# Rotated tile order for the sparse graph layers, a 30-slot gather ring with shared prefetch distances, and a GpSimd running sum in place of a PSUM accumulation

A Trainium2 kernel in raw Bass, reviewed for correctness before it was run.

## The reference

~~~python
import numpy as np
import jax
import jax.numpy as jnp
def _softmax(x, axis=-1):
    return jax.nn.softmax(x, axis=axis)
def _gelu(x):
    return jax.nn.gelu(x, approximate=True)
def _silu(x):
    return jax.nn.silu(x)
def _sigmoid(x):
    return jax.nn.sigmoid(x)
def _layernorm(x, axis=-1, eps=1e-05):
    m = jnp.mean(x, axis=axis, keepdims=True)
    v = jnp.var(x, axis=axis, keepdims=True)
    return (x - m) / jnp.sqrt(v + eps)
def _scatter_add(tgt, idx, src, axis=0):
    return tgt.at[idx].add(src)
def _segment_sum(src, seg, n):
    return jax.ops.segment_sum(src, seg, n)
kernel_name = 'mk_adj_preln_d2_adj_r2_9f16a1'
def setup_inputs(seed: int=0):
    np.random.seed(seed)
    _w = jnp.asarray
    def _rec_inputs():
        import jax
        import jax.numpy as jnp
        _gk = jax.random.key(seed)
        x = -0.0002928 + 1 * jax.random.normal(jax.random.fold_in(_gk, 1), (2048, 512), jnp.float32)
        _a = jax.random.bernoulli(jax.random.fold_in(_gk, 2), 0.000976562, (2048, 2048))
        _af = _a.astype(jnp.float32)
        adj = _af
        return (x, adj)
    x, adj = _rec_inputs()
    def _L0_gnn_setup():
        import jax, jax.numpy as jnp
        import numpy as np
        N = 2048
        D_IN = 512
        H = 16
        DH = D_IN // H
        ALPHA = 0.2
        MASK_VAL = -65500.0
        key = jax.random.key(seed)
        ks = jax.random.split(key, 7)
        x = jax.random.normal(ks[0], (N, D_IN), dtype=jnp.float32)
        adj = jax.random.randint(ks[1], (N, N), 0, 2).astype(jnp.float32)
        s = 1.0 / np.sqrt(D_IN)
        W_seq = jax.random.normal(ks[2], (D_IN, D_IN), dtype=jnp.float32) * s
        a1 = jax.random.normal(ks[3], (DH,), dtype=jnp.float32) / np.sqrt(DH)
        a2 = jax.random.normal(ks[4], (DH,), dtype=jnp.float32) / np.sqrt(DH)
        W_out = jax.random.normal(ks[5], (D_IN, D_IN), dtype=jnp.float32) * s
        b_out = jax.random.normal(ks[6], (D_IN,), dtype=jnp.float32) * 0.01
        return {'x': x, 'adj': adj, 'W_seq': W_seq, 'a1': a1, 'a2': a2, 'W_out': W_out, 'b_out': b_out}
    _L0_gnn_all = _L0_gnn_setup()
    _L0_gnn_in = {k: v for k, v in _L0_gnn_all.items() if k in ('W_seq', 'a1', 'a2', 'W_out', 'b_out')}
    del _L0_gnn_all
    def _L1_gnn_setup():
        import jax, jax.numpy as jnp
        import numpy as np
        import math
        SENT_DIM = 512
        N_SENT = 2048
        key = jax.random.key(seed)
        ks = jax.random.split(key, 8)
        D = SENT_DIM
        s = 1.0 / math.sqrt(D)
        return {'sent_embed': jax.random.normal(ks[0], (N_SENT, D), dtype=jnp.float32), 'adj_tensor': jax.random.randint(ks[1], (N_SENT, N_SENT), 0, 2).astype(jnp.float32), 'W_q': jax.random.uniform(ks[2], (D, D), jnp.float32, -s, s), 'b_q': jax.random.uniform(ks[3], (D,), jnp.float32, -s, s), 'W_k': jax.random.uniform(ks[4], (D, D), jnp.float32, -s, s), 'b_k': jax.random.uniform(ks[5], (D,), jnp.float32, -s, s), 'W_v': jax.random.uniform(ks[6], (D, D), jnp.float32, -s, s), 'b_v': jax.random.uniform(ks[7], (D,), jnp.float32, -s, s)}
    _L1_gnn_all = _L1_gnn_setup()
    _L1_gnn_in = {k: v for k, v in _L1_gnn_all.items() if k in ('W_q', 'b_q', 'W_k', 'b_k', 'W_v', 'b_v')}
    del _L1_gnn_all
    return {'x': x, 'adj': adj, 'L0_gnn_W_seq': _L0_gnn_in['W_seq'], 'L0_gnn_a1': _L0_gnn_in['a1'], 'L0_gnn_a2': _L0_gnn_in['a2'], 'L0_gnn_W_out': _L0_gnn_in['W_out'], 'L0_gnn_b_out': _L0_gnn_in['b_out'], 'L1_gnn_W_q': _L1_gnn_in['W_q'], 'L1_gnn_b_q': _L1_gnn_in['b_q'], 'L1_gnn_W_k': _L1_gnn_in['W_k'], 'L1_gnn_b_k': _L1_gnn_in['b_k'], 'L1_gnn_W_v': _L1_gnn_in['W_v'], 'L1_gnn_b_v': _L1_gnn_in['b_v']}
def reference(x, adj, L0_gnn_W_seq, L0_gnn_a1, L0_gnn_a2, L0_gnn_W_out, L0_gnn_b_out, L1_gnn_W_q, L1_gnn_b_q, L1_gnn_W_k, L1_gnn_b_k, L1_gnn_W_v, L1_gnn_b_v):
    import jax
    import jax.numpy as jnp
    def _L0_gnn_ref(x, adj, W_seq, a1, a2, W_out, b_out):
        import jax, jax.numpy as jnp
        import numpy as np
        N = 2048
        D_IN = 512
        H = 16
        DH = D_IN // H
        ALPHA = 0.2
        MASK_VAL = -65500.0
        seq = (x @ W_seq).reshape(N, H, DH)
        score1 = jnp.einsum('nhd,d->hn', seq, a1)
        score2 = jnp.einsum('nhd,d->hn', seq, a2)
        scores = score1[:, :, None] + score2[:, None, :]
        scores = jax.nn.leaky_relu(scores, negative_slope=ALPHA)
        scores = scores + (1.0 - adj)[None, :, :] * MASK_VAL
        attn = jax.nn.softmax(scores, axis=-1)
        hidden = jnp.einsum('hij,jhd->ihd', attn, seq).reshape(N, D_IN)
        hidden = hidden @ W_out + b_out
        return jax.nn.elu(hidden)
    def _L1_gnn_ref(sent_embed, adj_tensor, W_q, b_q, W_k, b_k, W_v, b_v):
        import jax, jax.numpy as jnp
        import numpy as np
        import math
        SENT_DIM = 512
        N_SENT = 2048
        q = sent_embed @ W_q.T + b_q
        k = sent_embed @ W_k.T + b_k
        v = sent_embed @ W_v.T + b_v
        scale = 1.0 / math.sqrt(sent_embed.shape[-1])
        z = scale * (q @ k.T)
        spare_z = z * adj_tensor
        spare_z = jnp.where(spare_z == 0.0, jnp.asarray(-10000.0, spare_z.dtype), spare_z)
        attn = jax.nn.softmax(spare_z, axis=1)
        out = attn @ v
        return jax.nn.relu(out)
    h = jnp.maximum(_layernorm(x, axis=-1), 0.0)
    x = x + _L0_gnn_ref(h, adj, L0_gnn_W_seq, L0_gnn_a1, L0_gnn_a2, L0_gnn_W_out, L0_gnn_b_out)
    h = jnp.maximum(_layernorm(x, axis=-1), 0.0)
    x = x + _L1_gnn_ref(h, adj, L1_gnn_W_q, L1_gnn_b_q, L1_gnn_W_k, L1_gnn_b_k, L1_gnn_W_v, L1_gnn_b_v)
    return x
_drawn_inputs = setup_inputs
def setup_inputs(seed=0):
    import zlib
    import numpy as np
    out = dict(_drawn_inputs(seed))
    spreads = {}
    factors = {'L0_gnn_b_out': 6.891,
     'L1_gnn_W_q': 5.975,
     'L1_gnn_b_q': 38.86,
     'L1_gnn_W_k': 6.163,
     'L1_gnn_b_k': 64.0,
     'L1_gnn_b_v': 3.703}
    for name, (base, spread) in spreads.items():
        noise = np.random.default_rng([zlib.crc32(name.encode()), seed]).standard_normal(out[name].shape)
        drawn = base * np.exp(spread * noise) if base else spread * noise
        out[name] = jnp.asarray(drawn.astype(out[name].dtype))
    for name, factor in factors.items():
        out[name] = (out[name] * factor).astype(out[name].dtype)
    return out
~~~

## The kernel before

This version passed the check below.

Parts that the change does not touch are left out, as marked.

~~~python
from contextlib import ExitStack
import concourse.bass as bass
from concourse import mybir
ALU = mybir.AluOpType
ACT = mybir.ActivationFunctionType
AX_X = mybir.AxisListType.X
F32 = mybir.dt.float32
I32 = mybir.dt.int32
U32 = mybir.dt.uint32
P = 128
N = 2048
D = 512
T = N // P
C = D // P
H = 16
DH = D // H
SX = D + 2 * H
EPS = 1e-5
ALPHA = 0.2
MASK = 65500.0
SCALE = float(D) ** -0.5
RING = 4
SG = D + H
TOP = 8
SLOT_TILES = [15, 11, 6, 3, 2, 1, 1, 1]
SLOTS = [sum(n > t for n in SLOT_TILES) for t in range(T)]
FIRST_SLOT = [sum(SLOTS[:t]) for t in range(T + 1)]
NSLOT = FIRST_SLOT[T]
REUSE = FIRST_SLOT[6]
LONE0 = 13
LONE = T - LONE0
LN = LONE * P
RUNS = []
for _t in range(T):
    if RUNS and RUNS[-1][2] == SLOTS[_t]:
        RUNS[-1][1] += 1
    else:
        RUNS.append([_t, 1, SLOTS[_t]])
RUNS = [r for r in RUNS if r[2]]
W2 = 2 * (DH + 1)
PAY = TOP + 2 + H
FAR = 1e30
LIMIT = 1e4
def build(nc, x, adj, w_seq_d, a1_d, a2_d, w_out_d, b_out_d, wq_d, bq_d, wk_d, bk_d, wv_d, bv_d, out):
    ctx = ExitStack()
    with ctx:
        def sb(name, shape, dt=F32, stack=ctx):
            return stack.enter_context(nc.sbuf_tensor(name, shape, dt))
        def sem(name):
            return ctx.enter_context(nc.semaphore(name))
        psum = ctx.enter_context(nc.psum_tensor("psum", [P, 8, 512], F32))
        bank = [psum[:, i, :] for i in range(8)]
        s2t_dram = nc.dram_tensor("s2t_dram", [H, N], F32, kind="Internal").ap()
        seq_dram = nc.dram_tensor("seq_dram", [N, SG], F32, kind="Internal").ap()
        record_dram = nc.dram_tensor("record_dram", [N, PAY], U32, kind="Internal").ap()
        h1_dram = nc.dram_tensor("h1_dram", [N, D], F32, kind="Internal").ap()
        s1t_dram = nc.dram_tensor("s1t_dram", [H, LN], F32, kind="Internal").ap()
        ident = sb("ident", [P, P])
        ones = sb("ones", [P, 512])
        w_seq = sb("w_seq", [P, C, D])
        w_out = sb("w_out", [P, C, D])
# ... lines 62 to 116 left out
        with block:
# ... lines 118 to 130 left out
            def _(pool):
                pool.memset(ones[:, :], 1.0).then_inc(const_ready, 1)
                pool.memset(ident[:, :], 0.0).then_inc(id_set, 1)
                pool.wait_ge(id_set, 1)
# ... lines 135 to 138 left out
                pool.iota(slot_no[:, :], pattern=[[1, TOP]], base=0, channel_multiplier=0,
                          allow_small_or_imprecise_dtypes=True).then_inc(id_set, 1)
                for t in range(T):
                    pool.wait_ge(var_ready, t + 1)
# ... lines 143 to 195 left out
            def _(dve):
# ... lines 197 to 214 left out
                def ln(t, b):
# ... lines 216 to 219 left out
                    step(dve.bn_aggr(mv[:, b, :], stats[:, b, :]))
                    dve.tensor_scalar(veps[:, b:b + 1], mv[:, b, 1:2], EPS, None, ALU.add).then_inc(var_ready, 1)
                def ln_bias(t, b):
                    dve.wait_ge(rstd_ready, t + 1)
# ... lines 224 to 275 left out
        PADT = 8
# ... lines 277 to 291 left out
        MASKS = len(SLOT_TILES) + 7
        block = nc.Block()
        with block:
            @block.gpsimd
            def _(pool):
                pool.memset(before[:, :], 0.0).then_inc(pool_step, 1)
                pool.iota(classes[:, :, :], pattern=[[1, TOP + 1], [0, T]], base=0, channel_multiplier=0,
                          allow_small_or_imprecise_dtypes=True).then_inc(masks_ready, 1)
                pool.wait_ge(pool_step, 1)
                pool.affine_select(out=before[:, :], in_=before[:, :], compare_op=ALU.is_ge, fill=1.0,
                                   base=0, pattern=[[-1, P]], channel_multiplier=1).then_inc(masks_ready, 1)
                for s, tiles in enumerate(SLOT_TILES):
                    pool.memset(caps[:, s:s + 1], float(tiles * P)).then_inc(masks_ready, 1)
                for a in scan:
                    pool.memset(a[:, :, :], 0.0).then_inc(masks_ready, 1)
# ... lines 307 to 310 left out
            def _(dve):
# ... lines 312 to 321 left out
                dve.tensor_reduce(max_h[:, :], seq_all[:, :, D:D + H].rearrange("p t h -> p h t"), AX_X, ALU.max).then_inc(max_ready, 1)
                step(dve.tensor_tensor(tmp[:, :, 0:TOP], values, values, ALU.mult))
                step(dve.tensor_tensor(tmp[:, :, 0:TOP], tmp[:, :, 0:TOP], values, ALU.not_equal))
                step(dve.tensor_reduce(bad[:, 0:1], tmp[:, :, 0:TOP], mybir.AxisListType.XY, ALU.add))
                step(dve.tensor_tensor(tmp[:, :, 0], square[:, :], deg[:, :], ALU.not_equal))
                step(dve.tensor_reduce(bad[:, 1:2], tmp[:, :, 0], AX_X, ALU.add))
                step(dve.tensor_tensor(tmp[:, :, :], seq_all[:, :, D:SX], seq_all[:, :, D:SX], ALU.mult))
                step(dve.tensor_scalar(tmp[:, :, :], tmp[:, :, :], LIMIT * LIMIT, None, ALU.is_gt))
                step(dve.tensor_reduce(bad[:, 2:3], tmp[:, :, :], mybir.AxisListType.XY, ALU.add))
                dve.wait_ge(rank_mm, 1)
                step(dve.tensor_copy(scan[0][:, :, PADT:], bank[5][:, 0:(TOP + 1) * T].rearrange("p (c t) -> p c t", t=T)))
                for k, d in enumerate((1, 2, 4, 8)):
                    a, b = scan[k % 2], scan[1 - k % 2]
                    step(dve.tensor_tensor(b[:, :, PADT:], a[:, :, PADT:], a[:, :, PADT - d:PADT + T - d], ALU.add))
                step(dve.tensor_copy(above[0][:, 0:TOP + 1], scan[0][:, :, PADT + T - 1]))
                for k, d in enumerate((1, 2, 4, 8)):
                    a, b = above[k % 2], above[1 - k % 2]
                    step(dve.tensor_tensor(b[:, 0:TOP + 1], a[:, 0:TOP + 1], a[:, d:d + TOP + 1], ALU.add))
                more = above[0][:, 1:TOP + 2]
                step(dve.tensor_tensor(tmp[:, 0, 0:TOP], more[:, 0:TOP], caps[:, :], ALU.is_gt))
                step(dve.tensor_scalar(tmp[:, 0, TOP:TOP + 1], more[:, 0:1], float(LONE0 * P), None, ALU.is_lt))
                step(dve.tensor_reduce(bad[:, 3:4], tmp[:, 0, 0:TOP + 1], AX_X, ALU.add))
                step(dve.tensor_reduce(tmp[:, 1, 0:1], bad[:, :], AX_X, ALU.add))
                dve.tensor_copy(bad[:, 0:1], tmp[:, 1, 0:1]).then_inc(bad_ready, 1)
                dve.wait_ge(rank_mm, 2)
                step(dve.tensor_tensor(place[:, :, :], scan[0][:, :, PADT - 1:PADT + T - 1],
                                       bank[6][:, 0:(TOP + 1) * T].rearrange("p (c t) -> p c t", t=T), ALU.add))
                step(dve.tensor_tensor(place[:, :, :], place[:, :, :], more.unsqueeze(2).to_broadcast([P, TOP + 1, T]), ALU.add))
                step(dve.tensor_tensor(place[:, :, :], place[:, :, :], hot[:, :, :], ALU.mult))
                step(dve.tensor_reduce(rank_f[:, :], place[:, :, :].rearrange("p c t -> p t c"), AX_X, ALU.add))
# ... lines 352 to 356 left out
                step(dve.tensor_reduce(max_t[:, :], bank[7][0:H, 0:P], AX_X, ALU.max))
                dve.tensor_scalar(diag[:, :], ident[0:H, 0:H], max_t[:, :], None, ALU.mult).then_inc(diag_ready, 1)
                dve.wait_ge(bad_mm, 1)
                dve.tensor_scalar(flag[:, :], bank[7][0:1, 128:129], 0.0, None, ALU.is_equal).then_inc(prep, 1)
                dve.wait_ge(max_mm, 1)
                step(dve.tensor_copy(s2_max[:, :], bank[7][:, 256:256 + H]))
                dve.tensor_tensor(b_exp[:, :, :], seq_all[:, :, D:D + H], s2_max[:, :].unsqueeze(1).to_broadcast([P, T, H]),
                                  ALU.subtract).then_inc(shift_ready, 1)
                dve.tensor_scalar(neg_s2[:, :, :], seq_all[:, :, D:D + H], -1.0, None, ALU.mult).then_inc(prep, 1)
            @block.tensor
            def _(pe):
                pe.wait_ge(hot_ready, 1)
                pe.matmul(bank[5][:, 0:(TOP + 1) * T], ones[:, 0:P], hot[:, :, :].rearrange("p c t -> p (c t)")).then_inc(rank_mm, 1)
                pe.wait_ge(masks_ready, 2)
                pe.matmul(bank[6][:, 0:(TOP + 1) * T], before[:, :], hot[:, :, :].rearrange("p c t -> p (c t)")).then_inc(rank_mm, 1)
# ... lines 372 to 380 left out
                pe.wait_ge(bad_ready, 1)
                pe.matmul(bank[7][:, 128:129], ones[:, 0:P], bad[:, 0:1]).then_inc(bad_mm, 1)
                pe.wait_ge(prep, 1)
                pe.matmul(bank[7][:, 256:256 + H], ones[0:H, 0:P], diag[:, :]).then_inc(max_mm, 1)
                for m in range(C):
                    pe.wait_ge(setup_copied, m + 1)
# ... lines 387 to 436 left out
def sparse_layers(nc, v):
# ... lines 438 to 443 left out
    with ctx:
        def sb(name, shape, dt=F32, stack=ctx):
            return stack.enter_context(nc.sbuf_tensor("s_" + name, shape, dt))
        def sem(name):
            return ctx.enter_context(nc.semaphore("s_" + name))
# ... lines 449 to 478 left out
        s2_col = [sb(f"s2_col{i}", [P, T], stack=lone_ctx) for i in range(2)]
        ev = sb("ev", [P, LONE + 1, W2], stack=lone_ctx)
        bt = sb("bt", [P, LONE, DH + 1], stack=lone_ctx)
        dt_ = sb("dt", [P, LONE, DH + 1], stack=lone_ctx)
        rec = sb("rec", [P, LONE, 1], stack=lone_ctx)
        block = nc.Block()
        with block:
            @block.gpsimd
            def _(pool):
                for t in range(T):
                    pool.indirect_dma_start(record_dram[:, :], bass.IndirectOffsetOnAxis(rank[:, t:t + 1], 0),
                                            record[:, t, :], None).then_inc(rec_stored, 16)
                pool.memset(ones_b[:, :], 1.0).then_inc(ones_set, 1)
                pool.wait_ge(tab_loaded, 16)
                for t in range(T):
                    pool.indirect_dma_start(x1[:, t, :], None, x[:, :],
                                            bass.IndirectOffsetOnAxis(own[:, t, :], 0)).then_inc(x_got, 16)
            @block.sync
            def _(sp):
                sp.wait_ge(rec_stored, T * 16)
                sp.dma_start(tab[:, :, :], record_dram.rearrange("(t p) c -> p t c", p=P)).then_inc(tab_loaded, 16)
                sp.wait_ge(s1_copied, 1)
                sp.dma_start(s1t_dram, s1t[:, :]).then_inc(s1_stored, 16)
                sp.wait_ge(s1_stored, 16)
                sp.dma_start(s1_bc[:, :, :].rearrange("p h n -> p (h n)"),
                             s1t_dram.rearrange("h n -> (h n)").partition_broadcast(P)).then_inc(s1_loaded, 16)
                sp.wait_ge(s1_loaded, 16)
            @block.tensor
            def _(pe):
                pe.wait_ge(tab_loaded, 16)
                for k in range(LONE):
                    last = pe.transpose(bank[0][0:H, k * P:(k + 1) * P], s1_rank[:, LONE0 + k, :], ident[:, :])
                last.then_inc(s1_tr, 1)
            @block.vector
            def _(dve):
                step = chain(dve, prep_step)
                dve.wait_ge(tab_loaded, 16)
                step(dve.tensor_tensor(a_fac[:, :, :], s1_rank[:, LONE0:T, :],
                                       s2_max[:, :].unsqueeze(1).to_broadcast([P, LONE, H]), ALU.add))
                step(dve.tensor_scalar(c_fac[:, :, :], a_fac[:, :, :], ALPHA - 1.0, 0.0, ALU.mult, ALU.min))
                dve.tensor_scalar(a_fac[:, :, :], a_fac[:, :, :], 1.0 - ALPHA, 0.0, ALU.mult, ALU.min).then_inc(fac_ready, 1)
                dve.wait_ge(s1_tr, 1)
                dve.tensor_copy(s1t[:, :], bank[0][0:H, 0:LN]).then_inc(s1_copied, 1)
                step(dve.tensor_tensor(valid[:, :, :], degree.unsqueeze(2).to_broadcast([P, T, TOP]),
                                       slot_no[:, :].unsqueeze(1).to_broadcast([P, T, TOP]), ALU.is_gt))
                dve.tensor_scalar(pen[:, :, :], valid[:, :, :], 1.0, FAR, ALU.subtract, ALU.mult)
                step(dve.tensor_scalar(has[:, :], degree, 1.0, None, ALU.min))
                dve.tensor_scalar(has_not[:, :], has[:, :], -1.0, 1.0, ALU.mult, ALU.add)
                dve.tensor_scalar(others[:, :], degree, -1.0, float(N), ALU.mult, ALU.add)
            @block.scalar
            def _(act):
                act.wait_ge(fac_ready, 1)
                act.activation(a_fac[:, :, :], a_fac[:, :, :], ACT.Exp)
                act.activation(c_fac[:, :, :], c_fac[:, :, :], ACT.Exp)
        wst_ready, p1_done, r1_done, p2_done, parts_free, sign_done, twos_done, mm_free, evac_free, act_own, e_step = (
            sem(k) for k in "wst_ready p1_done r1_done p2_done parts_free sign_done twos_done mm_free evac_free act_own e_step".split())
        block = nc.Block()
        with block:
            @block.vector
            def _(dve):
                cnt = [0]
                PER = 12
# ... lines 541 to 561 left out
                def evacuate(g, i, at):
# ... lines 563 to 581 left out
                    dve.tensor_tensor(lone[:, :, bass.ds(n * DH, DH)], bt[:, :, 0:DH],
                                      rec[:, :, :].to_broadcast([P, LONE, DH]), ALU.mult).then_inc(evac_free, 1)
                dve.sem_inc(evac_free, 2)
                weights(0, 0)
# ... lines 586 to 661 left out
        u_all = seq_all
        l0 = ctx.enter_context(ExitStack())
        G = sb("G", [P, REUSE, SG], stack=l0)
        sc = sb("sc", [P, NSLOT, H], stack=l0)
        top = sb("top", [P, T, H], stack=l0)
        hid = v["w_seq"][:, 0:2, :]
        tmp = v["w_seq"][:, 2:4, :]
        y = sb("y", [P, 2, D], stack=l0)
        e = sb("e", [P, 2, D], stack=l0)
        st6, mv2, ve, rs, nm = (sb(k, [P, 2, w], stack=l0) for k, w in (("st6", 6), ("mv2", 2), ("ve", 1), ("rs", 1), ("nm", 1)))
        hidT = hT[:, 0, :]
        h1T = hT[:, 1, :]
        GATHERED = 6
        AHEAD = 5
        def run_of(t):
            for r in RUNS:
                if r[0] == t:
                    return r
            return None
        block = nc.Block()
        with block:
            @block.gpsimd
            def _(pool):
                def gather(t):
                    if FIRST_SLOT[t] >= REUSE:
                        last_slot = FIRST_SLOT[t + 1] - 1 - REUSE
                        pool.wait_ge(hid_ready, sum(f <= last_slot for f in FIRST_SLOT[:T]))
                    for s in range(SLOTS[t]):
                        pool.indirect_dma_start(G[:, (FIRST_SLOT[t] + s) % REUSE, :], None, seq_dram[:, :],
                                                bass.IndirectOffsetOnAxis(tab[:, t, s:s + 1], 0)).then_inc(got0[t], 16)
                for t in range(GATHERED):
                    gather(t)
                for t in range(T):
                    r = run_of(t + AHEAD)
                    if r and r[0] >= GATHERED:
                        for k in range(r[0], r[0] + r[1]):
                            gather(k)
                    pool.wait_ge(var_ready, t + 1)
                    pool.tensor_tensor(rs[:, t % 2, :], ve[:, t % 2, :], power[:, :], ALU.pow).then_inc(rstd_ready, 1)
                    pool.wait_ge(h1_done, t + 1)
                    pool.indirect_dma_start(h1_dram[:, :], bass.IndirectOffsetOnAxis(own[:, t, :], 0),
                                            h_t[:, t % 2, :], None).then_inc(h1_stored[t % 2], 16)
                for i in range(2):
                    pool.wait_ge(h1_stored[i], T // 2 * 16)
            @block.vector
            def _(dve):
                step = chain(dve, g_step)
                runs_done, last_x1 = [0], [None]
                def scores(r):
                    t0, n, K = r
                    o = FIRST_SLOT[t0]
                    seg = sc[:, o:o + n * K, :].rearrange("p (n k) h -> p n k h", k=K)
                    for t in range(t0, t0 + n):
                        dve.wait_ge(got0[t], 16 * K)
                    s1 = s1_rank[:, t0:t0 + n, :].unsqueeze(2).to_broadcast([P, n, K, H])
                    step(dve.tensor_tensor(seg, G[:, o % REUSE:o % REUSE + n * K, D:SG].rearrange("p (n k) h -> p n k h", k=K), s1, ALU.add))
                    step(dve.scalar_tensor_tensor(seg, seg, ALPHA, seg, ALU.mult, ALU.max))
                    step(dve.tensor_tensor(seg, seg, pen[:, t0:t0 + n, 0:K].unsqueeze(3).to_broadcast([P, n, K, H]), ALU.add))
# ... lines 720 to 722 left out
                def normalise(r):
                    t0, n, K = r
                    o = FIRST_SLOT[t0]
                    seg = sc[:, o:o + n * K, :].rearrange("p (n k) h -> p n k h", k=K)
                    runs_done[0] += 1
# ... lines 728 to 731 left out
                def weighted(o, dst):
                    return dve.tensor_tensor(dst.rearrange("p (h d) -> p h d", h=H),
                                             G[:, o % REUSE, 0:D].rearrange("p (h d) -> p h d", h=H),
                                             sc[:, o, :].unsqueeze(2).to_broadcast([P, H, DH]), ALU.mult)
                def aggregate(t):
                    hb = hid[:, t % 2, :]
                    if t >= 2:
                        dve.wait_ge(hid_tr, t - 1)
                    if not SLOTS[t]:
                        dve.tensor_copy(hb, lone[:, t - LONE0, :]).then_inc(hid_ready, 1)
                        return
                    last = weighted(FIRST_SLOT[t], hb)
                    for s in range(1, SLOTS[t]):
                        tb = tmp[:, s % 2, :]
                        step(last)
                        step(weighted(FIRST_SLOT[t] + s, tb))
                        last = dve.tensor_tensor(hb, hb, tb, ALU.add)
                    if t >= LONE0:
                        step(last)
                        step(dve.tensor_scalar(hb, hb, has[:, t:t + 1], None, ALU.mult))
                        last = dve.scalar_tensor_tensor(hb, lone[:, t - LONE0, :], has_not[:, t:t + 1], hb, ALU.mult, ALU.add)
                    last.then_inc(hid_ready, 1)
                def elu_a(t):
                    b = t % 2
                    dve.wait_ge(proj_done, t + 1)
                    step(dve.tensor_tensor(y[:, b, :], bank[2 + b], bout_bc[:, :], ALU.add))
                    dve.tensor_scalar(e[:, b, :], y[:, b, :], 0.0, None, ALU.min).then_inc(elu_in, 1)
                    last_x1[0] = dve.scalar_tensor_tensor(x1[:, t, :], y[:, b, :], 0.0, x1[:, t, :], ALU.max, ALU.add)
                def elu_b(t):
# ... lines 761 to 764 left out
                    step(dve.bn_aggr(mv2[:, b, :], st6[:, b, :]))
                    dve.tensor_scalar(ve[:, b, :], mv2[:, b, 1:2], EPS, None, ALU.add).then_inc(var_ready, 1)
                def norm_bias(t):
                    b = t % 2
# ... lines 769 to 794 left out
            def _(act):
                runs = [0]
                for k in range(T + 3):
                    r = run_of(k)
                    if r:
                        t0, n, K = r
                        o = FIRST_SLOT[t0]
                        runs[0] += 1
                        act.wait_ge(sc_ready, runs[0])
                        act.activation(sc[:, o:o + n * K, :], sc[:, o:o + n * K, :], ACT.Exp).then_inc(sc_exp, 1)
                    if k >= 3:
                        t = k - 3
                        act.wait_ge(ln_ready, t + 1)
                        if t >= 2:
                            act.wait_ge(h1_tr, t - 1)
                            act.wait_ge(h1_stored[t % 2], 16 * (t // 2))
                        act.activation(h_t[:, t % 2, :], x1[:, t, :], ACT.Relu, bias=nm[:, t % 2, :],
                                       scale=rs[:, t % 2, :]).then_inc(h1_done, 1)
                    if k < T:
                        act.wait_ge(hid_tr, k + 1)
                        if k:
                            act.wait_ge(proj_done, k)
                        act.activation(hidT, bank[0], ACT.Copy).then_inc(hidT_done, 1)
                    if 2 <= k < T + 2:
                        act.wait_ge(elu_in, k - 1)
# ... lines 820 to 826 left out
            def _(pe):
                for k in range(T + 4):
# ... lines 829 to 841 left out
                            pe.matmul(bank[4 + t % 2], h1T[:, c * P:(c + 1) * P], w_qk[:, c, :],
                                      start=(c == 0), stop=(c == C - 1))
                        for c in range(C):
                            last = pe.matmul(bank[6][:, t:t + 1], h1T[:, c * P:(c + 1) * P], c_vec[:, c:c + 1],
                                             start=(c == 0), stop=(c == C - 1))
                        last.then_inc(u_done, 1)
                    if 3 <= k < T + 3:
                        t = k - 3
                        pe.wait_ge(h1_done, t + 1)
                        pe.matmul(bank[7], ones[:, 0:P], h_t[:, t % 2, :], start=(t == 0), stop=(t == T - 1))
                        if t:
                            pe.wait_ge(h1T_done, t)
                        for c in range(C):
                            last = pe.transpose(bank[1][:, c * P:(c + 1) * P], h_t[:, t % 2, c * P:(c + 1) * P], ident[:, :])
                        last.then_inc(h1_tr, 1)
                    if k < T:
                        pe.wait_ge(hidT_done, k + 1)
                        if k >= 2:
                            pe.wait_ge(elu_in, k - 1)
                        for c in range(C):
                            last = pe.matmul(bank[2 + k % 2], hidT[:, c * P:(c + 1) * P], w_out[:, c, :],
                                             start=(c == 0), stop=(c == C - 1))
                        last.then_inc(proj_done, 1)
        l0.close()
        z_ready, z_exp, agg_ready, a_tr, aT_done, o_done, o_ready, z_step, dot_done, base_ready, sums_ready, weights_ready = (
            sem(k) for k in "z_ready z_exp agg_ready a_tr aT_done o_done o_ready z_step dot_done base_ready sums_ready weights_ready".split())
        out_stored = [sem(f"out_stored{i}") for i in range(2)]
        l1 = ctx.enter_context(ExitStack())
        G1 = sb("G1", [P, REUSE, D], stack=l1)
        z = sb("z", [P, NSLOT], stack=l1)
        zq = sb("zq", [P, NSLOT], stack=l1)
        zc = sb("zc", [P, T], stack=l1)
        zm, e0, den, z_t = (sb(k, [P, T], stack=l1) for k in ("zm", "e0", "den", "z_t"))
        h_sum = sb("h_sum", [P, D], stack=l1)
        junk = sb("junk", [P, 2, D], stack=l1)
        y1 = sb("y1", [P, 2, D], stack=l1)
        o_t = sb("o_t", [P, 2, D], stack=l1)
        NONE = -10000.0
        assert all(SLOTS[:T - 1]) or SLOTS == sorted(SLOTS, reverse=True)
        block = nc.Block()
        with block:
            @block.gpsimd
            def _(pool):
                def gather(t):
                    if FIRST_SLOT[t] >= REUSE:
                        last_slot = FIRST_SLOT[t + 1] - 1 - REUSE
                        pool.wait_ge(agg_ready, sum(f <= last_slot for f in FIRST_SLOT[:T]))
                    for s in range(SLOTS[t]):
                        pool.indirect_dma_start(G1[:, (FIRST_SLOT[t] + s) % REUSE, :], None, h1_dram[:, :],
                                                bass.IndirectOffsetOnAxis(tab[:, t, s:s + 1], 0)).then_inc(got1[t], 16)
                for t in range(11):
                    gather(t)
                for t in range(T):
                    if t + 11 < T:
                        gather(t + 11)
                    pool.wait_ge(o_ready, t + 1)
                    pool.indirect_dma_start(out[:, :], bass.IndirectOffsetOnAxis(own[:, t, :], 0),
                                            o_t[:, t % 2, :], None).then_inc(out_stored[t % 2], 16)
                for i in range(2):
                    pool.wait_ge(out_stored[i], T // 2 * 16)
            @block.vector
            def _(dve):
                step = chain(dve, z_step)
                runs_done, dots = [0], [0]
                def views(r):
                    t0, n, K = r
                    o = FIRST_SLOT[t0]
                    return t0, n, K, *(a[:, o:o + n * K].rearrange("p (n k) -> p n k", k=K) for a in (z, zq))
                def bc(a, t0, n, K):
                    return a[:, t0:t0 + n].unsqueeze(2).to_broadcast([P, n, K])
                def scores(r):
                    t0, n, K, zz, qq = views(r)
                    for t in range(t0, t0 + n):
                        dve.wait_ge(got1[t], 16 * K)
                        for s in range(K):
                            k = FIRST_SLOT[t] + s
                            dots[0] += 1
                            if dots[0] > 2:
# ... lines 920 to 947 left out
                def aggregate(t):
                    hb = h_t[:, t % 2, :]
                    dve.wait_ge(base_ready, t + 1)
                    for s in range(SLOTS[t]):
# ... lines 952 to 955 left out
                        else:
                            last.then_inc(agg_ready, 1)
                def finish(t):
                    dve.wait_ge(o_done, t + 1)
# ... lines 960 to 977 left out
            def _(act):
                runs = [0]
                def base_of(t):
# ... lines 981 to 984 left out
                    if SLOTS[t]:
                        act.activation(h_t[:, t % 2, :], h_sum[:, :], ACT.Copy, scale=e0[:, t:t + 1]).then_inc(base_ready, 1)
                    else:
                        act.activation(h_t[:, t % 2, :], h_sum[:, :], ACT.Copy, scale=1.0 / N).then_inc(base_ready, 1)
                act.wait_ge(sums_ready, 1)
                for k in range(T):
                    r = run_of(k)
                    if r:
                        t0, n, K = r
                        o = FIRST_SLOT[t0]
                        runs[0] += 1
                        act.wait_ge(z_ready, runs[0])
                        act.activation(z[:, o:o + n * K], z[:, o:o + n * K], ACT.Exp)
                        act.activation(e0[:, t0:t0 + n], e0[:, t0:t0 + n], ACT.Exp).then_inc(z_exp, 1)
                        base_of(k)
                    if k + 1 < T and not run_of(k + 1):
                        base_of(k + 1)
                    act.wait_ge(a_tr, k + 1)
                    if k >= 2:
                        act.wait_ge(o_done, k - 1)
                    act.activation(hT[:, k % 2, :], bank[k % 2], ACT.Copy).then_inc(aT_done, 1)
            @block.tensor
            def _(pe):
                for k in range(T + 1):
                    if k < T:
                        if SLOTS[k]:
                            pe.wait_ge(agg_ready, k + 1)
                        else:
                            pe.wait_ge(base_ready, k + 1)
                        if k >= 2:
                            pe.wait_ge(aT_done, k - 1)
                        for c in range(C):
                            last = pe.transpose(bank[k % 2][:, c * P:(c + 1) * P], h_t[:, k % 2, c * P:(c + 1) * P], ident[:, :])
                        last.then_inc(a_tr, 1)
                    if k >= 1:
                        t = k - 1
# ... lines 1021 to 1027 left out
def dense_layers(nc, v):
    ctx = ExitStack()
    (x, adj, out, bank, ident, ones, seq_all, w_out, w_qk, wv_t, bout_bc, bv_bc, u_bias, c_vec, bqk, s2t_dram,
     h_t, hT) = (v[k] for k in (
        "x adj out bank ident ones seq_all w_out w_qk wv_t bout_bc bv_bc u_bias c_vec bqk s2t_dram h_t hT").split())
    with ctx:
        def sb(name, shape, dt=F32):
            return ctx.enter_context(nc.sbuf_tensor(name, shape, dt))
        def sem(name):
            return ctx.enter_context(nc.semaphore("dense_" + name))
# ... lines 1038 to 1051 left out
        x1_dram = nc.dram_tensor("x1_dram", [N, D], F32, kind="Internal").ap()
# ... lines 1053 to 1085 left out
        with block:
# ... lines 1087 to 1105 left out
            def dve_tail(dve, t):
# ... lines 1107 to 1110 left out
                dve.wait_ge(tail_step, at + 1)
                dve.tensor_scalar(e[:, :], y[:, :], 0.0, None, ALU.min).then_inc(y_ready, 1)
                dve.scalar_tensor_tensor(y[:, :], y[:, :], 0.0, xt[:, :], ALU.max, ALU.add).then_inc(tail_step, 1)
                dve.wait_ge(tail_step, at + 2)
# ... lines 1115 to 1121 left out
                dve.wait_ge(tail_step, at + 5)
                dve.tensor_scalar(small[:, 5:6], mv2[:, 1:2], EPS, None, ALU.add).then_inc(var_ready, 1)
                dve.wait_ge(rstd_ready, t + 1)
                dve.scalar_tensor_tensor(small[:, 4:5], mv2[:, 0:1], -1.0, small[:, 3:4], ALU.mult, ALU.mult).then_inc(ln_ready, 1)
                dve.wait_ge(h1_done, t + 1)
                dve.tensor_copy(col(h1, t, 0, D), h_t[:, 0, :]).then_inc(tail_step, 1)
                dve.wait_ge(tail_step, at + 6)
            @block.vector
            def _(dve):
                with dve.Fori(0, T) as t:
# ... lines 1132 to 1135 left out
                    with dve.Fori(0, H) as h:
# ... lines 1137 to 1139 left out
                        dve.tensor_scalar(s2_bc[:, :], s2_bc[:, :], seq_all[:, :, :].rearrange("p t n -> p (t n)")[:, bass.ds(t * SX + h + (D + H), 1)],
                                          None, ALU.add).then_inc(dve_step, 1)
                        dve.wait_ge(dve_step, at + 1)
                        dve.scalar_tensor_tensor(z[:, :], s2_bc[:, :], ALPHA, s2_bc[:, :], ALU.mult, ALU.max).then_inc(dve_step, 1)
                        dve.wait_ge(dve_step, at + 2)
                        dve.tensor_tensor(z[:, :], z[:, :], adj_t[:, :], ALU.add).then_inc(dve_step, 1)
                        dve.wait_ge(dve_step, at + 3)
                        dve.tensor_reduce(small[:, 0:1], z[:, :], AX_X, ALU.max, negate=True).then_inc(score_ready, 1)
                        for q in range(4):
                            dve.wait_ge(tr_done, k * 4 + q + 1)
# ... lines 1150 to 1153 left out
                        dve.wait_ge(pv_done, k + 2)
                        dve.tensor_scalar(hid[:, bass.ds(h * DH, DH)], bank[2][:, 0:DH], small[:, 2:3], None, ALU.mult).then_inc(head_done, 1)
                        dve.wait_ge(head_done, k * 2 + 2)
                    dve_tail(dve, t)
            @block.scalar
            def _(act):
                with act.Fori(0, T) as t:
# ... lines 1161 to 1168 left out
                    act.wait_ge(ln_ready, t + 1)
                    act.activation(h_t[:, 0, :], y[:, :], ACT.Relu, bias=small[:, 4:5], scale=small[:, 3:4]).then_inc(h1_done, 1)
                    act.wait_ge(h1_tr, t + 1)
                    act.activation(h1T[:, :, bass.ds(t * P, P)],
# ... lines 1173 to 1207 left out
        with block:
# ... lines 1209 to 1218 left out
            def _(dve):
                dve.memset(small[:, 7:8], 0.0).then_inc(o_ready, 1)
                with dve.Fori(0, T) as t:
# ... lines 1222 to 1231 left out
                    dve.wait_ge(l1_step, at + 6)
                    dve.tensor_reduce(small[:, 0:1], z[:, :], AX_X, ALU.max, negate=True).then_inc(z_ready, 1)
                    for q in range(4):
                        dve.wait_ge(p_tr, t * 4 + q + 1)
# ... lines 1236 to 1239 left out
                    dve.wait_ge(agg_done, t + 1)
                    dve.tensor_scalar(hid[:, :], bank[4][:, :], small[:, 2:3], None, ALU.mult).then_inc(agg_ready, 1)
                    dve.wait_ge(o_done, t + 1)
                    dve.tensor_tensor(e[:, :], bank[6][:, :], bv_bc[:, :], ALU.add).then_inc(l1_step, 1)
# ... lines 1244 to 1246 left out
                    dve.wait_ge(l1_step, at + 9)
                    dve.wait_ge(agg_ready, t + 1)
                    dve.memset(small[:, 7:8], 0.0).then_inc(o_ready, 1)
                    dve.wait_ge(out_stored, t * 16 + 16)
# ... lines 1251 to 1262 left out
            def _(pe):
                with pe.Fori(0, T) as t:
# ... lines 1265 to 1273 left out
                    for q in range(4):
                        for c in range(C):
                            pe.matmul(bank[q][:, :], uT[:, c, :], h1T[:, c, q * 512:(q + 1) * 512], start=(c == 0), stop=False)
                        pe.matmul(bank[q][:, :], cT[:, :], ones[0:1, :], start=False, stop=True).then_inc(z_done, 1)
                    pe.wait_ge(p_done, t + 1)
                    for q in range(4):
# ... lines 1280 to 1288 left out
                    last.then_inc(agg_done, 1)
                    pe.wait_ge(agg_ready, t + 1)
                    for c in range(C):
                        last = pe.transpose(bank[5][:, c * P:(c + 1) * P], hid[:, c * P:(c + 1) * P], ident[:, :])
# ... lines 1293 to 1299 left out
_INS = ["x", "adj", "L0_gnn_W_seq", "L0_gnn_a1", "L0_gnn_a2", "L0_gnn_W_out", "L0_gnn_b_out", "L1_gnn_W_q",
        "L1_gnn_b_q", "L1_gnn_W_k", "L1_gnn_b_k", "L1_gnn_W_v", "L1_gnn_b_v"]
def kernel(**inputs):
# ... lines 1303 to 1308 left out
    for name in _INS:
        a = _np.ascontiguousarray(inputs[name])
        arrays[f"in_{name}_dram"] = a
        args.append(nc.dram_tensor(f"in_{name}_dram", a.shape, _mybir.dt.from_np(a.dtype), kind="ExternalInput").ap())
    out = nc.dram_tensor("out_0_dram", (N, D), F32, kind="ExternalOutput").ap()
# ... lines 1314 to 1317 left out
~~~

## The change

The sparse path now visits the degree-ranked tiles starting at rank tile 11, so cheap one-neighbour tiles and the isolated-node tiles run first while gathers for the heavy tiles are in flight. The table is loaded in that rotated order by two DMAs. Slot counts, runs and lone-tile indices are all derived from `ORDER`. Both layers share `GATHERED` and `AHEAD` over a ring of 30 slots. The column sum of the normalised activations moves from a per-tile TensorE accumulation to a GpSimd accumulator, `h_acc`, followed by one closing matmul.

~~~diff
--- before.py
+++ after.py
@@ -22,22 +22,28 @@
 RING = 4
 SG = D + H
 TOP = 8
 SLOT_TILES = [15, 11, 6, 3, 2, 1, 1, 1]
-SLOTS = [sum(n > t for n in SLOT_TILES) for t in range(T)]
-FIRST_SLOT = [sum(SLOTS[:t]) for t in range(T + 1)]
+LONE_RANK = 13 * P
+FIRST_TILE = 11
+ORDER = [(k + FIRST_TILE) % T for k in range(T)]
+SLOTS = [sum(n > t for n in SLOT_TILES) for t in ORDER]
+FIRST_SLOT = [sum(SLOTS[:k]) for k in range(T + 1)]
 NSLOT = FIRST_SLOT[T]
-REUSE = FIRST_SLOT[6]
-LONE0 = 13
-LONE = T - LONE0
+REUSE = 30
+LONE0 = ORDER.index(LONE_RANK // P)
+LONE = T - LONE_RANK // P
 LN = LONE * P
 RUNS = []
-for _t in range(T):
-    if RUNS and RUNS[-1][2] == SLOTS[_t]:
+for _k in range(T):
+    if RUNS and RUNS[-1][2] == SLOTS[_k]:
         RUNS[-1][1] += 1
     else:
-        RUNS.append([_t, 1, SLOTS[_t]])
+        RUNS.append([_k, 1, SLOTS[_k]])
 RUNS = [r for r in RUNS if r[2]]
+assert all(FIRST_SLOT[r[0]] // REUSE == (FIRST_SLOT[r[0]] + r[1] * r[2] - 1) // REUSE for r in RUNS)
+GATHERED = 6
+AHEAD = 6
 W2 = 2 * (DH + 1)
 PAY = TOP + 2 + H
 FAR = 1e30
 LIMIT = 1e4
@@ -338,9 +344,9 @@
                     a, b = above[k % 2], above[1 - k % 2]
                     step(dve.tensor_tensor(b[:, 0:TOP + 1], a[:, 0:TOP + 1], a[:, d:d + TOP + 1], ALU.add))
                 more = above[0][:, 1:TOP + 2]
                 step(dve.tensor_tensor(tmp[:, 0, 0:TOP], more[:, 0:TOP], caps[:, :], ALU.is_gt))
-                step(dve.tensor_scalar(tmp[:, 0, TOP:TOP + 1], more[:, 0:1], float(LONE0 * P), None, ALU.is_lt))
+                step(dve.tensor_scalar(tmp[:, 0, TOP:TOP + 1], more[:, 0:1], float(LONE_RANK), None, ALU.is_lt))
                 step(dve.tensor_reduce(bad[:, 3:4], tmp[:, 0, 0:TOP + 1], AX_X, ALU.add))
                 step(dve.tensor_reduce(tmp[:, 1, 0:1], bad[:, :], AX_X, ALU.add))
                 dve.tensor_copy(bad[:, 0:1], tmp[:, 1, 0:1]).then_inc(bad_ready, 1)
                 dve.wait_ge(rank_mm, 2)
@@ -488,33 +494,35 @@
                 for t in range(T):
                     pool.indirect_dma_start(record_dram[:, :], bass.IndirectOffsetOnAxis(rank[:, t:t + 1], 0),
                                             record[:, t, :], None).then_inc(rec_stored, 16)
                 pool.memset(ones_b[:, :], 1.0).then_inc(ones_set, 1)
-                pool.wait_ge(tab_loaded, 16)
+                pool.wait_ge(tab_loaded, 32)
                 for t in range(T):
                     pool.indirect_dma_start(x1[:, t, :], None, x[:, :],
                                             bass.IndirectOffsetOnAxis(own[:, t, :], 0)).then_inc(x_got, 16)
             @block.sync
             def _(sp):
                 sp.wait_ge(rec_stored, T * 16)
-                sp.dma_start(tab[:, :, :], record_dram.rearrange("(t p) c -> p t c", p=P)).then_inc(tab_loaded, 16)
+                ranked = record_dram.rearrange("(t p) c -> p t c", p=P)
+                sp.dma_start(tab[:, 0:T - FIRST_TILE, :], ranked[:, FIRST_TILE:T, :]).then_inc(tab_loaded, 16)
+                sp.dma_start(tab[:, T - FIRST_TILE:T, :], ranked[:, 0:FIRST_TILE, :]).then_inc(tab_loaded, 16)
                 sp.wait_ge(s1_copied, 1)
                 sp.dma_start(s1t_dram, s1t[:, :]).then_inc(s1_stored, 16)
                 sp.wait_ge(s1_stored, 16)
                 sp.dma_start(s1_bc[:, :, :].rearrange("p h n -> p (h n)"),
                              s1t_dram.rearrange("h n -> (h n)").partition_broadcast(P)).then_inc(s1_loaded, 16)
                 sp.wait_ge(s1_loaded, 16)
             @block.tensor
             def _(pe):
-                pe.wait_ge(tab_loaded, 16)
+                pe.wait_ge(tab_loaded, 32)
                 for k in range(LONE):
                     last = pe.transpose(bank[0][0:H, k * P:(k + 1) * P], s1_rank[:, LONE0 + k, :], ident[:, :])
                 last.then_inc(s1_tr, 1)
             @block.vector
             def _(dve):
                 step = chain(dve, prep_step)
-                dve.wait_ge(tab_loaded, 16)
-                step(dve.tensor_tensor(a_fac[:, :, :], s1_rank[:, LONE0:T, :],
+                dve.wait_ge(tab_loaded, 32)
+                step(dve.tensor_tensor(a_fac[:, :, :], s1_rank[:, LONE0:LONE0 + LONE, :],
                                        s2_max[:, :].unsqueeze(1).to_broadcast([P, LONE, H]), ALU.add))
                 step(dve.tensor_scalar(c_fac[:, :, :], a_fac[:, :, :], ALPHA - 1.0, 0.0, ALU.mult, ALU.min))
                 dve.tensor_scalar(a_fac[:, :, :], a_fac[:, :, :], 1.0 - ALPHA, 0.0, ALU.mult, ALU.min).then_inc(fac_ready, 1)
                 dve.wait_ge(s1_tr, 1)
@@ -670,10 +678,10 @@
         e = sb("e", [P, 2, D], stack=l0)
         st6, mv2, ve, rs, nm = (sb(k, [P, 2, w], stack=l0) for k, w in (("st6", 6), ("mv2", 2), ("ve", 1), ("rs", 1), ("nm", 1)))
         hidT = hT[:, 0, :]
         h1T = hT[:, 1, :]
-        GATHERED = 6
-        AHEAD = 5
+        h_acc = sb("h_acc", [P, D], stack=l0)
+        summed = sem("summed")
         def run_of(t):
             for r in RUNS:
                 if r[0] == t:
                     return r
@@ -691,17 +699,22 @@
                                                 bass.IndirectOffsetOnAxis(tab[:, t, s:s + 1], 0)).then_inc(got0[t], 16)
                 for t in range(GATHERED):
                     gather(t)
                 for t in range(T):
-                    r = run_of(t + AHEAD)
-                    if r and r[0] >= GATHERED:
-                        for k in range(r[0], r[0] + r[1]):
-                            gather(k)
                     pool.wait_ge(var_ready, t + 1)
                     pool.tensor_tensor(rs[:, t % 2, :], ve[:, t % 2, :], power[:, :], ALU.pow).then_inc(rstd_ready, 1)
                     pool.wait_ge(h1_done, t + 1)
                     pool.indirect_dma_start(h1_dram[:, :], bass.IndirectOffsetOnAxis(own[:, t, :], 0),
                                             h_t[:, t % 2, :], None).then_inc(h1_stored[t % 2], 16)
+                    if t:
+                        pool.wait_ge(summed, t)
+                        pool.tensor_tensor(h_acc[:, :], h_acc[:, :], h_t[:, t % 2, :], ALU.add).then_inc(summed, 1)
+                    else:
+                        pool.tensor_copy(h_acc[:, :], h_t[:, 0, :]).then_inc(summed, 1)
+                    r = run_of(t + AHEAD)
+                    if r and r[0] >= GATHERED:
+                        for k in range(r[0], r[0] + r[1]):
+                            gather(k)
                 for i in range(2):
                     pool.wait_ge(h1_stored[i], T // 2 * 16)
             @block.vector
             def _(dve):
@@ -745,9 +758,9 @@
                         tb = tmp[:, s % 2, :]
                         step(last)
                         step(weighted(FIRST_SLOT[t] + s, tb))
                         last = dve.tensor_tensor(hb, hb, tb, ALU.add)
-                    if t >= LONE0:
+                    if LONE0 <= t < LONE0 + LONE:
                         step(last)
                         step(dve.tensor_scalar(hb, hb, has[:, t:t + 1], None, ALU.mult))
                         last = dve.scalar_tensor_tensor(hb, lone[:, t - LONE0, :], has_not[:, t:t + 1], hb, ALU.mult, ALU.add)
                     last.then_inc(hid_ready, 1)
@@ -806,8 +819,9 @@
                         t = k - 3
                         act.wait_ge(ln_ready, t + 1)
                         if t >= 2:
                             act.wait_ge(h1_tr, t - 1)
+                            act.wait_ge(summed, t - 1)
                             act.wait_ge(h1_stored[t % 2], 16 * (t // 2))
                         act.activation(h_t[:, t % 2, :], x1[:, t, :], ACT.Relu, bias=nm[:, t % 2, :],
                                        scale=rs[:, t % 2, :]).then_inc(h1_done, 1)
                     if k < T:
@@ -847,9 +861,8 @@
                         last.then_inc(u_done, 1)
                     if 3 <= k < T + 3:
                         t = k - 3
                         pe.wait_ge(h1_done, t + 1)
-                        pe.matmul(bank[7], ones[:, 0:P], h_t[:, t % 2, :], start=(t == 0), stop=(t == T - 1))
                         if t:
                             pe.wait_ge(h1T_done, t)
                         for c in range(C):
                             last = pe.transpose(bank[1][:, c * P:(c + 1) * P], h_t[:, t % 2, c * P:(c + 1) * P], ident[:, :])
@@ -861,8 +874,10 @@
                         for c in range(C):
                             last = pe.matmul(bank[2 + k % 2], hidT[:, c * P:(c + 1) * P], w_out[:, c, :],
                                              start=(c == 0), stop=(c == C - 1))
                         last.then_inc(proj_done, 1)
+                pe.wait_ge(summed, T)
+                pe.matmul(bank[7], ones[:, 0:P], h_acc[:, :])
         l0.close()
         z_ready, z_exp, agg_ready, a_tr, aT_done, o_done, o_ready, z_step, dot_done, base_ready, sums_ready, weights_ready = (
             sem(k) for k in "z_ready z_exp agg_ready a_tr aT_done o_done o_ready z_step dot_done base_ready sums_ready weights_ready".split())
         out_stored = [sem(f"out_stored{i}") for i in range(2)]
@@ -876,28 +891,30 @@
         junk = sb("junk", [P, 2, D], stack=l1)
         y1 = sb("y1", [P, 2, D], stack=l1)
         o_t = sb("o_t", [P, 2, D], stack=l1)
         NONE = -10000.0
-        assert all(SLOTS[:T - 1]) or SLOTS == sorted(SLOTS, reverse=True)
+        with_slots = [sum(n > 0 for n in SLOTS[:k]) for k in range(T + 1)]
         block = nc.Block()
         with block:
             @block.gpsimd
             def _(pool):
                 def gather(t):
                     if FIRST_SLOT[t] >= REUSE:
                         last_slot = FIRST_SLOT[t + 1] - 1 - REUSE
-                        pool.wait_ge(agg_ready, sum(f <= last_slot for f in FIRST_SLOT[:T]))
+                        pool.wait_ge(agg_ready, with_slots[sum(f <= last_slot for f in FIRST_SLOT[:T])])
                     for s in range(SLOTS[t]):
                         pool.indirect_dma_start(G1[:, (FIRST_SLOT[t] + s) % REUSE, :], None, h1_dram[:, :],
                                                 bass.IndirectOffsetOnAxis(tab[:, t, s:s + 1], 0)).then_inc(got1[t], 16)
-                for t in range(11):
+                for t in range(GATHERED):
                     gather(t)
                 for t in range(T):
-                    if t + 11 < T:
-                        gather(t + 11)
                     pool.wait_ge(o_ready, t + 1)
                     pool.indirect_dma_start(out[:, :], bass.IndirectOffsetOnAxis(own[:, t, :], 0),
                                             o_t[:, t % 2, :], None).then_inc(out_stored[t % 2], 16)
+                    r = run_of(t + AHEAD)
+                    if r and r[0] >= GATHERED:
+                        for k in range(r[0], r[0] + r[1]):
+                            gather(k)
                 for i in range(2):
                     pool.wait_ge(out_stored[i], T // 2 * 16)
             @block.vector
             def _(dve):
@@ -1007,9 +1024,9 @@
             def _(pe):
                 for k in range(T + 1):
                     if k < T:
                         if SLOTS[k]:
-                            pe.wait_ge(agg_ready, k + 1)
+                            pe.wait_ge(agg_ready, with_slots[k + 1])
                         else:
                             pe.wait_ge(base_ready, k + 1)
                         if k >= 2:
                             pe.wait_ge(aT_done, k - 1)
~~~

## The check

The check is the build for the chip, then a run in the instruction-level simulator with its race detector on. The run must end, and the outputs must be finite and agree with the reference within bounds. The ways it can end:

A. it passes
B. a data race: two accesses to the same memory (SBUF, PSUM or DRAM) that nothing orders, a PSUM bank conflict among them
C. a semaphore race: a wait that different increments can meet, or an increment or clear that is not ordered with a wait and can change what the wait sees
D. deadlock or hang: instructions wait on each other for ever, whether the build finds the cycle, the simulator stops, or the run times out
E. NaN or inf turns up in an output or on the way
F. wrong values: finite, but they differ from the reference by more than the check allows
G. a read of memory that was never written or still holds another tile's data, or an access out of bounds
H. the build refuses the kernel: no space, an operand or instruction that the hardware rules do not allow, or a check of the builder such as low-precision accumulation
I. the chip stops the program with an error

## The review, before the run

**Derived constants.**
- `ORDER` is 11..15, then 0..10. `SLOTS` is 1,1,1,1,0,8,5,4,3,3,3,2,2,2,2,2.
- `FIRST_SLOT` is 0,1,2,3,4,4,12,17,21,24,27,30,32,34,36,38,40.
- `LONE0` is 2 and `LONE` is 3, so positions 2, 3, 4 hold ranks 13, 14, 15.
- Runs start at 0 (four tiles), 5, 6, 7, 8 (three) and 11 (five). Run 8 uses slots 21..29. Run 11 uses 30..39, which wraps to 0..9. No run straddles the ring, and the assert agrees.

**Table load.** `tab[:, 0:5]` takes ranks 11..15 and `tab[:, 5:16]` takes 0..10, matching `ORDER`. Two DMAs add 16 each, and all three waits in that block became 32. SP's later work follows `s1_copied`, which follows the 32. `own`, `degree` and `s1_rank` are per-position views, so `valid`, `pen` and `has` follow the rotation. The count threshold keeps its rank meaning through `LONE_RANK`.

**Layer 0 ring.**
- Only tiles 11..15 reuse slots. Their `hid_ready` waits are 2, 4, 6, 6, 6.
- `hid_ready` rises once per tile, including slotless tile 4 through its `tensor_copy`. A count of 6 therefore covers tile 5, owner of slots 4..11.
- These gathers are issued after Pool's trip 5, which already required `h1_done` 6, so the waits are met.
- Previously run r was issued at the start of trip r-5. Now it is issued at the end of trip r-6, which is the same point in Pool's order, so no new cycle arises.

**`h_acc`.**
- Pool reads `h_t[t % 2]` after `h1_done`, and orders its own chain with `pool.wait_ge(summed, t)`.
- ACT overwrites that buffer only after `act.wait_ge(summed, t - 1)`, which is exactly tile t-2's add. It also keeps its `h1_tr` and `h1_stored` waits.
- `summed` reaches 16, and PE waits for `T` before the closing matmul.
- That matmul carries no increment, so `bank[7]` and the freed `h_acc` rely on the block boundary. The prep block already relies on it for ACT's `c_fac` and DVE's `others`.
- Every `h_acc` element is initialised by the copy at t=0. The sum is fp32 and independent of row order.

**Lone tiles.** `LONE0 <= t < LONE0 + LONE` blends positions 2 and 3. Position 4 takes `lone[:, 2, :]`. Under the old test, tiles 5..15 would have been blended too.

**Layer 1 counts.**
- `agg_ready` skips tile 4, so `with_slots` is needed. PE waits 1..4 for tiles 0..3, `base_ready` 5 for tile 4, then 5 for tile 5.
- Gather waits become 2, 4, 5, 5, 5. The fifth increment is tile 5.
- ACT's `base_of` calls still cover 0..15 in order: tiles 1..4 come from the `not run_of(k + 1)` branch and 5..8 from run starts.

**Layer 1 prefetch.** Run 6 now waits for `o_ready` 1, where tiles 0..10 were formerly queued without it. This deadlocks only if DVE scores run r before finishing tile r-6. The DVE loop is not shown. ACT consumes a run's scores at its own k, and PE projects one tile behind, so a lookahead of one or two and a finish lag of one or two leave slack. Pool issues each `out` store before the gathers, so `out_stored` waits are not blocked by them.

**Space.** `G` grows by 4×528×4 = 8448 bytes per partition, `h_acc` by 2048, and `G1` by 8192. `w_seq` is already recycled for scratch, which suggests a tight budget. The Trainium skill's SBUF page gives about 208 KiB usable. A rough tally lands near that limit, but the full allocation list is not shown.

**Least trusted places.** The SBUF budget comes first. The unseen DVE loops come second, for lookahead and for assumptions about which tile has no slots. The visible code consistently tests `SLOTS[t]` and `run_of`.

Chances: A 70%, B 5%, C 2%, D 7%, E 2%, F 4%, G 2%, H 7%, I 1%.

Forecast: A

## The result

The version passed the check.

## Which parts matter

Each of these was run through the same check:

- the change without its part at lines 499 to 516 (from `sp.dma_start(tab[:, :, :], record_dram.rearrange("(t p) c -> p t c", p`) of the kernel before: was refused by the build ("AssertionError: tensor_tensor free size mismatch: AP[0] has 48 elements per partition, AP[1] has 224 elements per partition /   line 1329, in kernel: build(nc, *args, out) /   line 440, in build: sparse_layers(nc, dict(locals()))")
- the change without its part at lines 749 to 851 (from `if t >= LONE0:`) of the kernel before: was refused by the build ("IndexError: index 3 for dimension 1 is out of range [0, 3) for [128, 3, 512]. Note bass does not support negative indexing. /   line 440, in build: sparse_layers(nc, dict(locals())) /   line 719, in sparse_layers: @block.vector")

## Why

The check passed, so every place below held in the simulator. The two runs with a part left out decide two index points. The rest is argued from the lines.

**Lone tiles.** `LONE0` is now 2 and `LONE` is 3.
- Factor slice: `s1_rank[:, LONE0:LONE0 + LONE, :]` gives 3 × 16 = 48 elements per partition, matching `a_fac`. The run that kept the old `LONE0:T` and the old table load was refused: "AP[0] has 48 elements per partition, AP[1] has 224 elements per partition". The 224 is 14 × 16.
- Blend: `if LONE0 <= t < LONE0 + LONE:` keeps `t - LONE0` below 3. The run with the old `if t >= LONE0:` was refused with "index 3 for dimension 1 is out of range [0, 3)". Index 3 is position 5, since 5 - `LONE0` is 3; position 4 has no slots and returns early with index 2.

**Table order.** Two DMAs put ranks 11..15 in positions 0..4 and ranks 0..10 in positions 5..15, as `ORDER` does. Both add 16 to `tab_loaded`, and the three waits ask for 32. A wait left at 16 would not prove that either half had landed. This is not run: the first reduced version stops at the build, and it restores the single load, so it would not have tested this.

**Ring.** Run 8 fills slots 21..29, which ends exactly at `REUSE = 30`. Run 11 fills 30..39 and wraps to 0..9, so every `G[:, o % REUSE:o % REUSE + n * K, ...]` slice is contiguous. With the old size of 26, run 8 would straddle the end, and the new assert would refuse it (not run).

In layer 0 the reusing tiles wait for `hid_ready` 2, 4, 6, 6, 6. Every tile raises that semaphore, the slotless one included.

**Slotless tile in the middle.** In layer 1 position 4 raises no `agg_ready`. `with_slots` turns positions into real counts:
- The gather waits become 2, 4, 5, 5, 5.
- PE waits for 5 at position 5 and 15 at position 15.

The old `k + 1` would ask for 16 of 15 increments at the last position, so PE could not finish (not run). The removed assert would have refused the rotated `SLOTS`, which has a zero among its first 15 entries and is not sorted.

**`h_acc`.**
- Pool adds `h_t[t % 2]` after `h1_done`, and each add first waits for the previous one with `pool.wait_ge(summed, t)`.
- ACT overwrites that buffer for tile t after `act.wait_ge(summed, t - 1)`, which is the add of tile t-2. The `h1_stored` wait alone would not cover it, because Pool issues the store before the add. Whether dropping the new wait would leave that read unordered is not shown. Pool waits for the same count at its trip t-1, before it computes the `rs` that ACT uses for tile t, and the lines of `norm_bias` that would carry this order to `ln_ready` are left out. The second reduced version lacked the wait too, but it stopped at the build.
- PE waits for `summed` to reach `T`, which is 16, and then issues one matmul with no increment. Nothing inside the block orders its read of `h_acc` or its write of `bank[7]` against later use. The block boundary must do it, and the race detector raised nothing.

**Prefetch.** In layer 0 Pool issues run 11 at the end of trip 5, after `h1_done` 6. ACT gives that increment at its k = 8 and needs run 11 at k = 11. Run 6 is issued at the end of trip 0, after ACT's k = 3, and is needed at k = 6.

**Not settled.** The DVE main loops are left out, so the full absence of a cycle between `o_ready` and the gathers rests on the pass. No run isolates the ring size, `with_slots`, `summed` or the load waits. Nothing shown says whether the new order is faster, and the SBUF margin is unknown beyond the fact that it fits.

## On a chip

Nothing shown ran on a chip. The ordering of `h_acc` rests on explicit `summed` waits in the code, and that of the closing matmul on the block boundary.

## The review in hindsight

The forecast was right. The deciding step was to expand `SLOTS` and `FIRST_SLOT` into numbers and then recompute each wait. That showed `hid_ready` counting every tile while `agg_ready` skips position 4, which is why only layer 1 needs `with_slots`. Matching `summed, t - 1` to the add of tile t-2 closed the main new hazard.

One sentence is off: "Under the old test, tiles 5..15 would have been blended too." The run with that part left out stops at the build, before position 5 is blended. At position 5 the index `t - LONE0` is 3, `lone` has three entries, and the build refuses the kernel.

The SBUF budget was named as the least trusted place, and the build settled that it fits. The doubt about the unseen DVE loops was fair, because those lines are left out. The argument for layer 1's later prefetch stayed an estimate of slack rather than a count.

## What to carry to other kernels

When tiles are visited in a new order, write out the slot counts and recompute every wait. A semaphore raised only by tiles with work must be waited on by a count of those tiles, not by position. Range tests and slices that relied on a group lying at the end, such as `t >= LONE0` and `LONE0:T`, need an upper bound once the group moves; both reduced runs were refused at exactly these. When one load becomes two that are in flight together on one semaphore, every waiter must ask for the full sum, since the Trainium skill's "DMA: Bandwidth & Descriptors" says partial completions of two transfers can fill a smaller count.
